# A change to a kernel

A Trainium2 kernel in raw Bass. Each change is traced through the code before it is run; then its result is given, and at the end why.

## The inputs

From the reference program:

~~~python
kernel_name = 'mk_adaln_ffn_d2_seqx_r4_058f0b'
~~~

The reference program's inputs, by name, type and shape:

~~~text
x: float32 [32, 64, 1024]
itok_B_0_7: int32 [32]
itok_B_78_3631: int32 [32]
L0_cond_W: float32 [1024, 1024]
L0_cond_Wr: float32 [8, 1024]
L0_cond_A: float32 [8, 16, 1024]
L0_cond_B: float32 [8, 1024, 16]
L0_ffn_Wq: float32 [64, 1024]
L0_ffn_Wr: float32 [48, 64]
L0_ffn_aux_keys: float32 [256, 64]
L0_ffn_aux_values: float32 [256, 1024]
L0_ffn_Wvd: float32 [64, 1024]
L0_ffn_Wvu: float32 [1024, 64]
L0_ffn_Wu1: float32 [256, 1024]
L0_ffn_bu1: float32 [256]
L0_ffn_Wu2: float32 [1, 256]
L0_ffn_bu2: float32 [1]
L0_ffn_gate_w1: float32 []
L0_ffn_gate_bias: float32 []
L0_ffn_log_rel: float32 [256]
L1_cond_log_dt: float32 [64]
L1_cond_C: float32 [64, 64, 2]
L1_cond_log_A_real: float32 [64, 64]
L1_cond_A_imag: float32 [64, 64]
L1_cond_D: float32 [64]
L1_ffn_c1_w: float32 [16, 1024]
L1_ffn_c2_w: float32 [3584, 16]
L1_ffn_w1: float32 [3584, 1024]
L1_ffn_w2t: float32 [3584, 1024]
~~~

## The kernel

This version passes the check below. Parts that the changes do not touch are left out, as marked.

~~~python
from contextlib import ExitStack
import numpy as np
import concourse.bass as bass
from concourse import mybir
F32 = mybir.dt.float32
F16 = mybir.dt.float16
I32 = mybir.dt.int32
ALU = mybir.AluOpType
ACT = mybir.ActivationFunctionType
AX_X = mybir.AxisListType.X
P = 128
B, H, L = 32, 64, 1024
TOK = B * H
KT = L // P
GT = 512
NG = TOK // GT
TPG = GT // P
BPT = P // H
HPG = H // NG
NE, RK = 8, 16
BOT, RD, NS = 64, 48, 256
# ... lines 22 to 26 left out
CI = 4
# ... lines 28 to 30 left out
PAIR = 2 * P
STEP = 2
NT = TOK // P
SPC = NT // STEP
ST = STEP * P
# ... lines 36 to 39 left out
S_W = 64.0
# ... lines 41 to 45 left out
C_TB, C_TA, C_POS, C_EXP, C_PHA, C_PHB, C_SGN, C_ONE, C_E64, C_ID = 0, 32, 64, 72, 80, 81, 82, 83, 84, 85
# ... lines 47 to 61 left out
class Arena:
    def __init__(self, region, words):
        self.region, self.words, self.at = region, words, 0
    def take(self, shape, dt=F32, parts=P):
        n = int(np.prod(shape))
        words = n if dt != F16 else (n + 1) // 2
        words = (words + 7) // 8 * 8
        ap = self.region[0:parts, self.at:self.at + words]
        if dt != F32:
            ap = ap.bitcast(dt)
        ap = ap[:, 0:n]
        self.at += words
        assert self.at <= self.words, (self.at, self.words)
        if len(shape) == 2:
            ap = ap.rearrange("p (a b) -> p a b", a=shape[0])
        elif len(shape) == 3:
            ap = ap.rearrange("p (a b c) -> p a b c", a=shape[0], b=shape[1])
        return ap
def build(nc, xT, WT, WrT, AT, BT, WqT, Wr, Wr2T, keysT, valuesT, WvdT, WvuT, Wu1T, bu1, Wu2, bu2, gate_w1,
          gate_bias, log_rel, log_dt, Cri, lar, aim, Dh, c1P, c2T, w1L, w2, ids, lens, consts, out):
    with ExitStack() as ctx:
        def sem(name):
            return ctx.enter_context(nc.semaphore(name))
        OUT = ctx.enter_context(nc.sbuf_tensor("OUT", [P, KT, TOK], F32))
        XF = ctx.enter_context(nc.sbuf_tensor("XF", [P, KT * TOK], F32))
        WORDS = 20440
        AR = ctx.enter_context(nc.sbuf_tensor("AR", [P, WORDS], F32))
        PS = ctx.enter_context(nc.psum_tensor("PS", [P, 8, 512], F32))
        PSH = PS[:, :, :].bitcast(F16)
        kp = [nc.dram_tensor(n, (H, KROWS), F16).ap() for n in ("taps_hi", "taps_lo")]
        xr = Arena(XF, KT * TOK)
        Wsp = [xr.take([KT, L], F16) for _ in range(2)]
        xsp = [xr.take([KT, GT], F16) for _ in range(2)]
        hsp = [xr.take([KT, GT], F16) for _ in range(2)]
        assert xr.at == KT * TOK
        xr = Arena(XF, KT * TOK)
# ... lines 98 to 105 stand in the diff
        Bsp = [a.take([L], F16) for _ in range(2)]
        Qsp = [a.take([KT, BOT + 1], F16) for _ in range(2)]
        Rsp = [a.take([KT, NE], F16) for _ in range(2)]
        h32 = a.take([2, GT])
        sq = a.take([GT])
        acc = a.take([GT])
        ones = sq[:, 0:P]
        gl = a.take([2, GT])
        Gx, gTs = gl[:, 0, :], gl[:, 1, :]
        hg32 = a.take([GT])
        kf = hg32[0:TA, :].rearrange("p (h b) -> p h b", h=HPG)
        hgsp = [a.take([GT], F16) for _ in range(2)]
# ... lines 118 to 124 stand in the diff
        mg = [a.take([HPG, TB]) for _ in range(2)]
        lrel = a.take([NS])
        small = a.take([20, SN])
        gts = a.take([7, TPG * NE])
        gs = a.take([6, TPG])
        st = a.take([3, TOK // P])
# ... lines 131 to 154 stand in the diff
        t_ = [small[:, 11 + i, :] for i in range(9)]
        f = Arena(AR, WORDS)
# ... lines 157 to 172 left out
        f2.at = w2_at
# ... lines 174 to 180 left out
        f2.at = m_at
        y32 = f2.take([2, KT * 2 * B])
# ... lines 183 to 189 stand in the diff
        s_xh = sem("x_hi_made")
        s_xl = sem("x_lo_made")
        s_pre = sem("prep_product")
        s_prev = sem("prep_evacuated")
        s_lg = sem("logits_ready")
        s_ha = sem("lora_down_ready")
        s_base = sem("h0_ready")
        s_d = sem("expert_gap_ready")
        s_ex = sem("expert_exp_ready")
        s_gx = sem("gates_spread")
        s_gT = sem("gates_turned")
        s_gTs = sem("gates_turned_in_sbuf")
        s_hg = sem("gated_down_ready")
        s_hgh = sem("gated_hi_made")
        s_hgl = sem("gated_lo_made")
        s_hev = sem("h0_in_sbuf")
        s_hh = sem("h0_hi_made")
        s_hl = sem("h0_lo_made")
        s_oadd = sem("h0_added_to_x")
        s_sq = sem("h0_squares_summed")
# ... lines 210 to 212 left out
        s_gl = sem("gelu_done")
        s_sc = sem("scores_ready")
        s_scr = sem("scores_read")
        s_t = sem("attention_masked")
        s_e = sem("attention_exp_done")
        s_st = sem("token_sums_ready")
        s_str = sem("token_sums_read")
        s_rexp = sem("state_exp_small")
        s_dsm = sem("state_reciprocal")
        s_ph = sem("state_phases_ready")
        s_phd = sem("state_waves_done")
        s_L = sem("state_factors_ready")
        s_k = sem("taps_ready")
        s_kc = sem("taps_split")
# ... lines 227 to 231 left out
        s_wvu = sem("Wvu_loaded")
# ... lines 233 to 237 left out
        s_gate = sem("gate_ready")
        s_ulp = sem("x1_lo_made_by_gpsimd")
# ... lines 240 to 242 left out
        s_out = sem("out_stored")
# ... lines 244 to 252 stand in the diff
        s_ul = sem("x1_lo_made")
# ... lines 254 to 257 left out
        s_y = sem("y_masked")
        s_yh = sem("y_hi_made")
        s_yl = sem("y_lo_made")
# ... lines 261 to 265 left out
        s_a1l = sem("rank_lo_made")
# ... lines 267 to 274 left out
        s_ml = sem("hidden_lo_made")
# ... lines 276 to 283 stand in the diff
        ]
# ... lines 285 to 290 left out
        u1v = Wu1T.rearrange("(k p) e -> p k e", p=P)
# ... lines 292 to 300 stand in the diff
            return v[:, :, bass.ds(h, n), :] if n > 1 else v[:, :, bass.ds(h, 1), :].rearrange("p k c b -> p k (c b)")
        def tok(g):
            return bass.ds(g * GT, GT)
        small_loads = [
# ... lines 305 to 311 left out
        for half in range(2):
            r = slice(SN * half, SN * half + SN)
            small_loads += [(logs[r, 1, :], lar), (aim_s[r, :], aim), (cr_s[r, :], Cri[0]), (ci_s[r, :], Cri[1])]
        small_loads += [(logs[:, 0, :], log_dt.partition_broadcast(P)), (Dall[TA - 1:TA, :], Dh)]
        fold_wr = ph[0][0:RD, 0:2, :].rearrange("p a b -> p (a b)")
# ... lines 317 to 323 stand in the diff
            (vT, valuesT.rearrange("(k p) n -> p k n", p=P)), (vdT, WvdT.rearrange("(k p) e -> p k e", p=P)),
        ]
        NSM = len(small_loads)
        w1v = w1L.rearrange("t p c -> (t p) c")
        def w1_source(pair, q):
            return w1v[bass.ds(pair * P, P), q * 512:q * 512 + 512]
# ... lines 330 to 337 left out
        def chunk_pieces(s, phase, last=False):
# ... lines 339 to 359 left out
        def ring_slot(part, ring, at):
# ... lines 361 to 366 stand in the diff
            return bass.AP(tensor=src.tensor, offset=src.offset, ap=[[TB, TA], [1, TB]])
        block = ctx.enter_context(nc.Block())
        @block.sync
# ... lines 370 to 386 stand in the diff
                    for hh in range(HPG):
                        sp.dma_start(tap_rows(i, g, hh), ksp[i][:, hh, :]).then_inc(s_kst, 16)
            sp.wait_ge(s_kc, START + 2 * NG)
            for i in range(2):
# ... lines 391 to 397 stand in the diff
            sp.dma_start(id32, consts[:, C_ID:C_ID + P]).then_inc(s_lenl, 16)
            sp.wait_ge(s_kst, 32 + 32 * HPG * NG)
            def toeplitz(h, i):
                for j in range(2):
                    src = kp[j][bass.ds(h, 1), 0:L]
                    src = bass.AP(tensor=src.tensor, offset=src.offset, ap=[[1, P], [1, L]])
# ... lines 404 to 455 left out
        def _(pe):
            def mm3(dst, lhs, rhs, k, n, more=False):
                (lh, ll), (rh, rl) = lhs, rhs
# ... lines 459 to 535 stand in the diff
                mm.then_inc(s_k, 1)
                pe.wait_ge(s_sq, START + 2 * KT * g + 2 * KT)
# ... lines 538 to 578 stand in the diff
                    if i % 2 == 0:
                        pe.wait_ge(s_y, START + 4 * q)
                    pe.wait_ge(s_tp[i % 4], 32 * (2 * q + i // 4 + 1))
                    bank = PS[:, pair, :].rearrange("p (i c b) -> p i c b", i=KT, c=2)
                    for d in range(KT):
                        dst = bank[:, d:KT, i % 2, :]
# ... lines 585 to 588 left out
                        mm = pe.matmul(dst, tl, uh, start=False, stop=(d == KT - 1))
# ... lines 590 to 684 left out
        def _(act):
            act.wait_ge(s_pz, 2)
            for dst, src in small_loads:
# ... lines 688 to 713 stand in the diff
                act.activation(gTs, PS[:, 4, :], ACT.Copy).then_inc(s_gTs, 1)
                act.wait_ge(s_hg, g + 1)
                act.activation(hgsp[0], hg32, ACT.Copy).then_inc(s_hgh, 1)
                for o in range(KT):
# ... lines 718 to 734 stand in the diff
                for n in range(2):
                    act.wait_ge(s_u, 2 * g + n + 1)
                    act.activation(gl[:, n, :], PS[:, 6 + n, :], ACT.Gelu_apprx_tanh, bias=bu1s[:, n:n + 1]).then_inc(s_gl, 1)
# ... lines 738 to 761 stand in the diff
            act.wait_ge(s_lenl, 48)
            act.activation(idF, id32, ACT.Copy).then_inc(s_idf, 1)
            act.activation(len_f, len_i, ACT.Copy).then_inc(s_lenf, 1)
# ... lines 765 to 846 left out
        def _(dve):
            done = [0]
            def step(ins):
                ins.then_inc(s_dve, 1)
                done[0] += 1
# ... lines 852 to 865 stand in the diff
            done[0] = 1
            dve.wait_ge(s_small, 16 * NSM)
            step(dve.tensor_copy(ids_f, ids_i))
            step(dve.tensor_tensor(b5, cst[:, C_EXP:C_EXP + NE].unsqueeze(1).broadcast_to([P, TOK // P, NE]),
                                   ids_f.unsqueeze(2).broadcast_to([P, TOK // P, NE]), ALU.is_equal))
# ... lines 871 to 877 stand in the diff
            def wide(ap, n):
# ... lines 879 to 882 left out
            def group(g, last=False):
# ... lines 884 to 914 left out
                dve.tensor_tensor(hgsp[1], hg32, hgsp[0], ALU.subtract).then_inc(s_hgl, 1)
                for o in range(KT):
                    dve.wait_ge(s_hh, KT * g + o + 1)
# ... lines 918 to 924 stand in the diff
                    dve.tensor_tensor(SA.rearrange("p (a n) -> p a n", a=2), PS[:, 1 + 3 * (t % 2), :].rearrange("p (a n) -> p a n", a=2),
                                      lrel.unsqueeze(1).broadcast_to([P, 2, NS]), ALU.add).then_inc(s_scr, 1)
                    dve.wait_ge(s_scr, START + TPG * g + t + 1)
                    step(dve.max(v8, SA[:, 0:NS]))
                    dve.wait_ge(s_e, START + TPG * g + t)
                    step(dve.match_replace(tm, v8, SA[:, 0:NS], -3.0e38))
# ... lines 931 to 936 stand in the diff
                step(dve.scalar_tensor_tensor(out=kf[:, :, TB - 1], in0=Dall[:, bass.ds(g * HPG, HPG)], scalar=S_W,
                                              in1=kf[:, :, TB - 1], op0=ALU.mult, op1=ALU.add))
# ... lines 939 to 947 stand in the diff
            dve.wait_ge(s_sq, START + 2 * KT * NG)
# ... lines 949 to 951 left out
            dve.scalar_tensor_tensor(out=gate[:, 1, :], in0=st[:, 1, :], scalar=1.0 / L, in1=gate[:, 1, :], op0=ALU.mult,
                                     op1=ALU.subtract).then_inc(s_var, 1)
# ... lines 954 to 960 stand in the diff
            step(dve.tensor_scalar(gate[:, 5, :], gate[:, 5, :], 0.0, 5.0, ALU.max, ALU.min))
            step(dve.tensor_scalar(gate[:, 6, :], gate[:, 5, :], -0.5, 1.0 / 1.5, ALU.add, ALU.mult))
            dve.tensor_scalar(gate[:, 6, :], gate[:, 6, :], 0.0, 1.0, ALU.max, ALU.min).then_inc(s_un, 1)
            dve.wait_ge(s_sg, 1)
            step(dve.tensor_scalar(gate[:, 8, :], gate[:, 7, :], 0.05, None, ALU.is_ge))
# ... lines 966 to 983 stand in the diff
            dve.wait_ge(s_lenf, 1)
            dve.wait_ge(s_aux, KT * NG)
# ... lines 986 to 1114 left out
        def _(pool):
            done = [0]
            def step(ins):
                ins.then_inc(s_pool, 1)
                done[0] += 1
                pool.wait_ge(s_pool, done[0])
# ... lines 1121 to 1186 left out
            def group(g):
                hs = bass.ds(g * HPG, HPG)
                def head(x):
                    return x[:, hs].unsqueeze(2).broadcast_to([P, HPG, TB])
                def ramp(at):
                    return cst[:, at:at + TB].unsqueeze(1).broadcast_to([P, HPG, TB])
                E2, EA, EB = ph
                tt(E2, head(th_s), ramp(C_TB), ALU.mult)
                ts(E2, E2, cst[:, C_PHA:C_PHA + 1], 0.0, ALU.add, ALU.add)
                fraction(E2, E2, mg[0])
                tt(EA, head(th_s), ramp(C_TA), ALU.mult)
                ts(EB, EA, cst[:, C_PHB:C_PHB + 1], 0.0, ALU.add, ALU.add)
                ts(EA, EA, cst[:, C_PHA:C_PHA + 1], 0.0, ALU.add, ALU.add)
                fraction(EB, EB, mg[0])
                fraction(EA, EA, mg[0])
                tt(mg[1], head(R_s), ramp(C_TA), ALU.mult)
                pool.tensor_tensor(mg[0], head(R_s), ramp(C_TB), ALU.mult).then_inc(s_ph, 1)
                for o in range(KT):
                    pool.wait_ge(s_hev, START + KT * g + o + 1)
                    pool.wait_ge(s_sq, START + 2 * (KT * g + o))
                    if o == 0:
                        pool.wait_ge(s_st, g)
                        pool.tensor_tensor(acc, h32[:, 0, :], h32[:, 0, :], ALU.mult).then_inc(s_sq, 2)
                        continue
                    pool.tensor_tensor(sq, h32[:, o % 2, :], h32[:, o % 2, :], ALU.mult).then_inc(s_sq, 1)
                    pool.wait_ge(s_sq, START + 2 * (KT * g + o) + 1)
                    pool.tensor_tensor(acc, acc, sq, ALU.add).then_inc(s_sq, 1)
                pool.wait_ge(s_phd, 5 * g + 5)
                tt(E2, E2, mg[0], ALU.mult)
                tt(EA, EA, mg[1], ALU.mult)
                tt(EB, EB, mg[1], ALU.mult)
                tt(EA, EA, head(s1_s), ALU.mult)
                tt(EB, EB, head(s2_s), ALU.mult)
                pool.tensor_tensor(EA, EA, EB, ALU.add).then_inc(s_L, 1)
                pool.wait_ge(s_k, g + 1)
# ... lines 1222 to 1228 stand in the diff
def kernel(**inputs):
# ... lines 1230 to 1283 left out
~~~

## The check

Each version is built for the chip and then run in the instruction-level simulator with its race detector on. The run must end, and the outputs must be finite and agree with the reference within bounds. A version can fail by a data race, a semaphore race, a deadlock, NaN or inf, wrong values, a read of memory that it has not written, or a refusal by the build. The simulator fills memory that was never written with NaN and refuses most reads of bytes that still belong to an earlier tile.

## Change 1, to the kernel above

~~~diff
--- before.py
+++ after.py
@@ -98,8 +98,12 @@
         fsp = [xr.take([KT, TOK], F16) for _ in range(2)]
         a = Arena(AR, WORDS)
         cst = a.take([C_N])
-        e_all = a.take([TOK // P, NS])
-        stage = [e_all[:, 4 * i:4 * i + 4, :].rearrange("p a b -> p (a b)") for i in range(2)]
+        stage = [a.take([L]) for _ in range(4)]
+        e_g = stage[0].rearrange("p (t n) -> p t n", t=TPG)
+        eT = stage[1].rearrange("p (n t) -> p n t", n=2)
+        z_at = a.at - 2 * L
+        z_all = AR[:, z_at:z_at + TOK]
+        zsp = stage[0].bitcast(F16).rearrange("p (g t) -> p g t", g=NG)
         u1_at = a.at
         U1 = [a.take([KT, UH], F16) for _ in range(2)]
         Asp = [a.take([KT, P], F16) for _ in range(2)]
@@ -118,7 +122,7 @@
         ksp = [a.take([HPG, TB], F16, TA) for _ in range(2)]
         qT = a.take([GT])
         MK = a.take([2 * NS])
-        AV = a.take([2, BOT])
+        AV = a.take([2, 2 * BOT])
         SA = a.take([2 * NS])
         tm = a.take([NS])
         ph = [a.take([HPG, TB]) for _ in range(3)]
@@ -131,24 +135,21 @@
         seall = a.take([TOK // P])
         nm = a.take([2])
         v8 = a.take([8])
-        b5 = a.take([TOK // P, NE])
-        gate = a.take([12, TOK // P])
+        gate = a.take([12, NT])
+        b5 = gate[:, 0:NE, :].rearrange("p a b -> p (a b)").rearrange("p (t e) -> p t e", t=NT)
+        zpad = gate[:, NE:12, :].rearrange("p a b -> p (a b)").bitcast(F16)
         scal = a.take([8])
         bu1s = a.take([2])
         wu2s = a.take([2])
         ids_i = tm[:, 0:TOK // P].bitcast(I32)
         ids_f = tm[:, TOK // P:2 * TOK // P]
-        zpad = a.take([P], F16)
         Dall = a.take([H], F32, TA)
         c = Arena(AR, WORDS)
         c.at = u1_at
-        wvu = c.take([L])
-        zT = c.take([GT])
-        c = Arena(AR, WORDS)
-        c.at = u1_at + 2048
-        eT = c.take([2, GT])
-        eg = c.take([2, NS])
+        wvu32 = c.take([L])
+        wvu = [c.take([L], F16) for _ in range(2)]
         ident = cst[:, C_ID:C_ID + P]
+        diag = [x.rearrange("p (t c) -> p t c", t=TPG) for x in (gl[:, 0, :], gl[:, 1, :], MK, SA)]
         logs, exps = small[:, 0:2, :], small[:, 2:4, :]
         dt_s, are_s = exps[:, 0, :], exps[:, 1, :]
         aim_s, cr_s, ci_s, R_s, th_s, s1_s, s2_s = (small[:, i, :] for i in range(4, 11))
@@ -183,7 +184,8 @@
         f2.at = mk_at
         ymask = f2.take([KT, 2 * B])
         s_x = sem("x_loaded")
-        s_stage = [sem("stage0_loaded"), sem("stage1_loaded")]
+        s_xp = [sem(f"x_piece{i}_loaded") for i in range(KT // 2)]
+        s_stage = [sem(f"stage{i}_loaded") for i in range(4)]
         s_shi = sem("stage_hi_made")
         s_slo = sem("stage_lo_made")
         s_small = sem("small_loaded")
@@ -244,9 +246,15 @@
         s_gsum = sem("log_var_summed")
         s_eT = sem("attention_turned")
         s_eTs = sem("attention_turned_in_sbuf")
-        s_eg = sem("attention_gated")
+        s_dg = sem("gates_on_diagonal")
+        s_gb = sem("gates_spread_over_partitions")
+        s_zg = sem("memory_gated")
+        s_zh = sem("memory_hi_made")
+        s_zl = sem("memory_lo_made")
+        s_wh = sem("Wvu_hi_made")
+        s_wl = sem("Wvu_lo_made")
         s_z = sem("memory_read")
-        s_zTs = sem("memory_in_sbuf")
+        s_zc = sem("memory_reading_copied")
         s_aux = sem("memory_out_ready")
         s_x1 = sem("x1_ready")
         s_uh = sem("x1_hi_made")
@@ -276,8 +284,7 @@
         s_o = sem("ffn_out_ready")
         s_oa = sem("ffn_out_added")
         START = 2
-        from_start = [s_str, s_scr, s_hev, s_kc, s_gl, s_oadd, s_sq, s_zTs, s_x1, s_z, s_eTs, s_eT, s_y, s_yh, s_yl, s_a1l,
-                    s_oa, s_o, s_e]
+        from_start = [s_str, s_scr, s_hev, s_kc, s_gl, s_oadd, s_sq, s_x1, s_y, s_yh, s_yl, s_a1l, s_oa, s_o, s_e]
         pieces = [
             (Rsp[0], Rsp[1], WrT.rearrange("(k p) e -> p k e", p=P), [KT, NE], S_R),
             (Asp[0], Asp[1], AT.rearrange("(k p) e -> p k e", p=P), [KT, P], S_W),
@@ -292,9 +299,14 @@
         pieces += [(U1[0][:, 4 * i:4 * i + 4, :], U1[1][:, 4 * i:4 * i + 4, :], u1v[:, 4 * i:4 * i + 4, :], [4, UH], 1.0)
                    for i in range(2)]
         NPC = len(pieces)
-        N_A, N_W, N_ALL = 2, 2 + KT, NPC
+        N_A = 2
+        XP = KT // 2
+        BANK0 = [2, 3, 5, 6, 7, 2, 3, 5]
+        WIDE = 5
+        def h_bank(o, is_first):
+            return BANK0[o] if is_first else 2 + o % 2
         def staged(n, shape):
-            s = stage[n % 2][:, 0:int(np.prod(shape))]
+            s = stage[n % 4][:, 0:int(np.prod(shape))]
             return s.rearrange("p (a b) -> p a b", a=shape[0]) if len(shape) == 2 else s
         def head_of(x, h, n):
             v = x.rearrange("p k (b h) -> p k h b", h=H)
@@ -317,7 +329,7 @@
         fold_wr2 = ph[0][0:BOT, 2:4, :].rearrange("p a b -> p (a b)")[:, 0:RD]
         fold_keys = ph[0][0:BOT, 4:12, :].rearrange("p a b -> p (a b)")
         fold_rk = ph[1][0:RD, 0:8, :].rearrange("p a b -> p (a b)")
-        vT = e_all[:, 8:16, :]
+        vT = OUT[:, :, 3 * GT:3 * GT + NS]
         vdT = gl.rearrange("p a b -> p (a b)")[:, 0:KT * BOT].rearrange("p (k e) -> p k e", k=KT)
         small_loads += [
             (fold_wr, Wr), (fold_wr2, Wr2T), (fold_keys, keysT),
@@ -361,6 +373,7 @@
             flat = w1_flat(part) if ring == 1 else w2r[part].rearrange("p a b -> p (a b)")
             return flat[:, at:at + 512]
         POOL_DEN, POOL_HALF = 31, 34
+        PREV = 5
         KST_FIRST, KST_GROUP = 32, 32 * HPG
         def tap_rows(i, g, hh):
             src = kp[i][bass.ds(g * HPG + hh, 1), 0:L]
@@ -370,17 +383,20 @@
         def _(sp):
             xv = xT.rearrange("(k p) t -> p k t", p=P)
             ov = out.rearrange("(k p) t -> p k t", p=P)
-            sp.dma_start(OUT[:, :, 0:GT], xv[:, :, 0:GT]).then_inc(s_x, 16)
             for n, (hi, lo, src, shape, _) in enumerate(pieces):
-                if n >= 2:
-                    sp.wait_ge(s_shi, n - 1)
-                    sp.wait_ge(s_slo, n - 1)
-                sp.dma_start(staged(n, shape), src).then_inc(s_stage[n % 2], 16)
+                if N_A <= n < N_A + KT and n % 2 == 0:
+                    k = n - N_A
+                    sp.dma_start(OUT[:, k:k + 2, 0:GT], xv[:, k:k + 2, 0:GT]).then_inc(s_xp[k // 2], 16)
+                if n >= 4:
+                    sp.wait_ge(s_shi, n - 3)
+                    sp.wait_ge(s_slo, n - 3)
+                sp.dma_start(staged(n, shape), src).then_inc(s_stage[n % 4], 16)
             sp.wait_ge(s_pz, 2)
             for i in range(2):
                 sp.dma_start(kp[i][:, L:KROWS], zpad[0:H, :]).then_inc(s_kst, 16)
+            sp.wait_ge(s_pre, 2)
             with sp.Fori(0, NG - 1) as g:
-                sp.wait_ge(s_x, g * 16 + 16)
+                sp.wait_ge(s_xh, XP + g)
                 sp.dma_start(OUT[:, :, tok(g + 1)], xv[:, :, tok(g + 1)]).then_inc(s_x, 16)
                 sp.wait_ge(s_kc, START + 2 * g + 2)
                 for i in range(2):
@@ -391,7 +407,8 @@
                 for hh in range(HPG):
                     sp.dma_start(tap_rows(i, NG - 1, hh), ksp[i][:, hh, :]).then_inc(s_kst, 16)
             sp.wait_ge(s_u, 2 * NG)
-            sp.dma_start(wvu[0:BOT, :], WvuT).then_inc(s_wvu, 16)
+            for i in range(2):
+                sp.dma_start(wvu32[BOT * i:BOT * i + BOT, :], WvuT).then_inc(s_wvu, 16)
             sp.wait_ge(s_aux, KT * NG)
             sp.dma_start(len_i, lens.partition_broadcast(P)).then_inc(s_lenl, 16)
             sp.dma_start(posF, consts[:, C_POS:C_POS + KT], allow_slow_non_contiguous=True).then_inc(s_lenl, 16)
@@ -459,77 +476,125 @@
                 pe.matmul(dst, lh, rh, start=(k == 0), stop=False)
                 pe.matmul(dst, lh, rl, start=False, stop=False)
                 return pe.matmul(dst, ll, rh, start=False, stop=(k == n - 1 and not more))
-            pe.wait_ge(s_small, 16 * NSM)
-            pe.matmul(PS[0:RD, 0, 0:NS], fold_wr2, fold_keys, start=True, stop=True).then_inc(s_pre, 1)
-            for n in range(2):
-                for k in range(KT):
-                    mm = pe.matmul(PS[:, 1, BOT * n:BOT * n + BOT], vT[:, k, n * P:n * P + P], vdT[:, k, :],
-                                   start=(k == 0), stop=(k == KT - 1))
-            mm.then_inc(s_pre, 1)
-            pe.wait_ge(s_prev, 1)
-            pe.matmul(PS[0:BOT, 2, 0:NS], fold_wr, fold_rk, start=True, stop=True).then_inc(s_pre, 1)
-            pe.wait_ge(s_prev, 4)
-            def group(g):
-                pe.wait_ge(s_xh, g + 1)
-                pe.wait_ge(s_xl, g + 1)
-                pe.wait_ge(s_shi, N_A)
-                pe.wait_ge(s_slo, N_A)
-                pe.wait_ge(s_str, START + g)
+            def fold():
+                pe.wait_ge(s_small, 16 * NSM)
+                pe.matmul(PS[0:RD, 4, 0:NS], fold_wr2, fold_keys, start=True, stop=True).then_inc(s_pre, 1)
+                for n in range(2):
+                    for k in range(KT):
+                        mm = pe.matmul(PS[:, 1, BOT * n:BOT * n + BOT], vT[:, k, n * P:n * P + P], vdT[:, k, :],
+                                       start=(k == 0), stop=(k == KT - 1))
+                mm.then_inc(s_pre, 1)
+                pe.wait_ge(s_prev, 1)
+                pe.matmul(PS[0:BOT, 4, 0:NS], fold_wr, fold_rk, start=True, stop=True).then_inc(s_pre, 1)
+                pe.wait_ge(s_prev, PREV)
+            def read_memory(g):
                 for t in range(TPG):
-                    for k in range(KT):
-                        mm = mm3(PS[:, 0, NE * t:NE * t + NE], [x[:, k, t * P:t * P + P] for x in xsp],
-                                 [w[:, k, :] for w in Rsp], k, KT)
-                mm.then_inc(s_lg, 1)
-                pe.wait_ge(s_scr, START + TPG * g)
-                for k in range(KT):
-                    mm = mm3(PS[:, 1, :], [w[:, k, :] for w in Asp], [x[:, k, :] for x in xsp], k, KT)
-                mm.then_inc(s_ha, 1)
-                def base(o):
-                    for k in range(KT):
-                        mm3(PS[:, 2 + o % 2, :], [w[:, k, o * P:o * P + P] for w in Wsp],
+                    pe.wait_ge(s_e, START + TPG * g + t + 1)
+                    if t == 2:
+                        pe.wait_ge(s_eTs, 2 * g + 1)
+                    for n in range(2):
+                        at = ((t % 2) * 2 + n) * P
+                        mm = pe.transpose(PS[:, 6, at:at + P], e_g[:, t, n * P:n * P + P], ident)
+                    if t % 2:
+                        mm.then_inc(s_eT, 1)
+                pe.wait_ge(s_eTs, 2 * g + 2)
+                for n in range(2):
+                    mm = pe.matmul(PS[:, 5, :], AV[:, n, :], eT[:, n, :], start=(n == 0), stop=(n == 1))
+                mm.then_inc(s_z, 1)
+            def group(g, is_first=False):
+                def x_split(k):
+                    if is_first and k % 2 == 0:
+                        pe.wait_ge(s_xh, k // 2 + 1)
+                        pe.wait_ge(s_xl, k // 2 + 1)
+                def base(o, ks=range(KT)):
+                    for k in ks:
+                        mm3(PS[:, h_bank(o, is_first), :], [w[:, k, o * P:o * P + P] for w in Wsp],
                             [x[:, k, :] for x in xsp], k, KT, more=True)
                 def lora(o):
+                    dst = PS[:, h_bank(o, is_first), :]
                     (bh, bl), (gh, gl_) = [w[:, o * P:o * P + P] for w in Bsp], hgsp
-                    pe.matmul(PS[:, 2 + o % 2, :], bh, gh, start=False, stop=False)
-                    pe.matmul(PS[:, 2 + o % 2, :], bh, gl_, start=False, stop=False)
-                    pe.matmul(PS[:, 2 + o % 2, :], bl, gh, start=False, stop=True).then_inc(s_base, 1)
-                pe.wait_ge(s_shi, N_W)
-                pe.wait_ge(s_slo, N_W)
-                pe.wait_ge(s_hev, START + KT * g)
-                base(0)
-                pe.wait_ge(s_gx, g + 1)
-                for t in range(TPG):
-                    mm = pe.transpose(PS[:, 4, t * P:t * P + P], Gx[:, t * P:t * P + P], ident)
-                mm.then_inc(s_gT, 1)
-                base(1)
-                pe.wait_ge(s_hgh, g + 1)
-                pe.wait_ge(s_hgl, g + 1)
-                pe.wait_ge(s_shi, NPC)
-                pe.wait_ge(s_slo, NPC)
-                lora(0)
-                lora(1)
-                for o in range(2, KT):
-                    pe.wait_ge(s_hev, START + KT * g + o - 1)
-                    base(o)
-                    lora(o)
+                    pe.matmul(dst, bh, gh, start=False, stop=False)
+                    pe.matmul(dst, bh, gl_, start=False, stop=False)
+                    pe.matmul(dst, bl, gh, start=False, stop=True).then_inc(s_base, 1)
+                def logits():
+                    for t in range(TPG):
+                        for k in range(KT):
+                            mm = mm3(PS[:, 0, NE * t:NE * t + NE], [x[:, k, t * P:t * P + P] for x in xsp],
+                                     [w[:, k, :] for w in Rsp], k, KT)
+                    mm.then_inc(s_lg, 1)
+                def down(ks=range(KT)):
+                    for k in ks:
+                        mm = mm3(PS[:, 1, :], [w[:, k, :] for w in Asp], [x[:, k, :] for x in xsp], k, KT)
+                    if k == KT - 1:
+                        mm.then_inc(s_ha, 1)
+                def turn_gates():
+                    pe.wait_ge(s_gx, g + 1)
+                    for t in range(TPG):
+                        mm = pe.transpose(PS[:, 4, t * P:t * P + P], Gx[:, t * P:t * P + P], ident)
+                    mm.then_inc(s_gT, 1)
+                if is_first:
+                    pe.wait_ge(s_shi, N_A)
+                    pe.wait_ge(s_slo, N_A)
+                    for k in range(KT):
+                        x_split(k)
+                        down([k])
+                        if k == KT - 1:
+                            logits()
+                        pe.wait_ge(s_shi, N_A + k + 1)
+                        pe.wait_ge(s_slo, N_A + k + 1)
+                        for o in range(WIDE):
+                            base(o, [k])
+                    pe.wait_ge(s_shi, NPC)
+                    pe.wait_ge(s_slo, NPC)
+                    turn_gates()
+                    pe.wait_ge(s_hgh, g + 1)
+                    pe.wait_ge(s_hgl, g + 1)
+                    for o in range(WIDE):
+                        lora(o)
+                    for o in range(WIDE, KT):
+                        pe.wait_ge(s_hev, START + o - WIDE + 1)
+                        base(o)
+                        lora(o)
+                    fold()
+                else:
+                    pe.wait_ge(s_xh, XP + g)
+                    pe.wait_ge(s_xl, XP + g)
+                    logits()
+                    pe.wait_ge(s_scr, START + TPG * g)
+                    down()
+                    for o in range(KT):
+                        pe.wait_ge(s_hev, START + KT * g + o - 1)
+                        base(o)
+                        if o == 0:
+                            turn_gates()
+                            continue
+                        if o == 1:
+                            pe.wait_ge(s_hgh, g + 1)
+                            pe.wait_ge(s_hgl, g + 1)
+                            lora(0)
+                        lora(o)
+                        if o == 2:
+                            pe.wait_ge(s_str, START + g)
+                            pe.wait_ge(s_kc, START + 2 * g)
+                            read_memory(g - 1)
                 pe.wait_ge(s_one, 1)
-                pe.wait_ge(s_hh, KT * g + KT)
-                pe.wait_ge(s_hl, KT * g + KT)
-                pe.wait_ge(s_kc, START + 2 * g)
+                pe.wait_ge(s_zc, g)
                 for k in range(KT):
+                    pe.wait_ge(s_hh, KT * g + k + 1)
+                    pe.wait_ge(s_hl, KT * g + k + 1)
                     mm = mm3(PS[0:BOT + 1, 5, :], [w[:, k, :] for w in Qsp], [x[:, k, :] for x in hsp], k, KT)
                 mm.then_inc(s_q, 1)
-                pe.wait_ge(s_gl, START + 2 * g)
                 for n in range(2):
                     for k in range(KT):
                         mm = mm3(PS[:, 6 + n, :], [w[:, k, n * P:n * P + P] for w in U1], [x[:, k, :] for x in hsp], k, KT)
                     mm.then_inc(s_u, 1)
                 pe.wait_ge(s_qT, g + 1)
-                for t in range(TPG):
-                    if t >= 2:
-                        pe.wait_ge(s_scr, START + TPG * g + t - 1)
+                def scores(t):
+                    pe.wait_ge(s_scr, START + TPG * g + t - 1)
                     pe.matmul(PS[:, 1 + 3 * (t % 2), :], qT[0:BOT, t * P:t * P + P], MK[0:BOT, :],
                               start=True, stop=True).then_inc(s_sc, 1)
+                scores(0)
+                scores(1)
                 pe.wait_ge(s_L, g + 1)
                 for h in range(HPG):
                     mm = pe.matmul(PS[0:TA, 5, h * TB:h * TB + TB], ph[1][:, h, :], ph[0][:, h, :], start=True, stop=True)
@@ -538,41 +603,39 @@
                 pe.wait_ge(s_gl, START + 2 * g + 2)
                 for t in range(TPG):
                     c = slice(t * P, t * P + P)
-                    pe.matmul(PS[:, 0, 64 + t:65 + t], qT[0:BOT + 1, c], cst[0:BOT + 1, C_E64:C_E64 + 1], start=True, stop=True)
-                    pe.matmul(PS[:, 0, 68 + t:69 + t], acc[:, c], cst[:, C_ONE:C_ONE + 1], start=True, stop=True)
-                    pe.matmul(PS[:, 0, 72 + t:73 + t], gl[:, 0, c], wu2s[:, 0:1], start=True, stop=False)
-                    mm = pe.matmul(PS[:, 0, 72 + t:73 + t], gl[:, 1, c], wu2s[:, 1:2], start=False, stop=True)
+                    pe.matmul(PS[:, 6, t:t + 1], qT[0:BOT + 1, c], cst[0:BOT + 1, C_E64:C_E64 + 1], start=True, stop=True)
+                    pe.matmul(PS[:, 6, 4 + t:5 + t], acc[:, c], cst[:, C_ONE:C_ONE + 1], start=True, stop=True)
+                    pe.matmul(PS[:, 6, 8 + t:9 + t], gl[:, 0, c], wu2s[:, 0:1], start=True, stop=False)
+                    mm = pe.matmul(PS[:, 6, 8 + t:9 + t], gl[:, 1, c], wu2s[:, 1:2], start=False, stop=True)
                 mm.then_inc(s_st, 1)
-            with pe.Fori(0, NG - 1) as g:
+                scores(2)
+                scores(3)
+            group(0, is_first=True)
+            with pe.Fori(1, NG - 1) as g:
                 group(g)
             group(NG - 1)
+            pe.wait_ge(s_str, START + NG)
+            pe.wait_ge(s_kc, START + 2 * NG)
+            read_memory(NG - 1)
             pe.wait_ge(s_lvs, 1)
-            pe.matmul(PS[:, 0, 0:1], ones, gate[:, 3, 0:1], start=True, stop=True).then_inc(s_gsum, 1)
-            pe.wait_ge(s_wvu, 16)
-            pe.wait_ge(s_e, START + NG * TPG)
-            pe.wait_ge(s_gate, 1)
-            def mix(g):
-                for t in range(TPG):
-                    pe.wait_ge(s_eg, TPG * g + t + 1)
-                    pe.wait_ge(s_eTs, START + TPG * g + t - 1)
-                    for n in range(2):
-                        mm = pe.transpose(PS[:, t % 2, n * P:n * P + P], eg[:, t % 2, n * P:n * P + P], ident)
-                    mm.then_inc(s_eT, 1)
-                pe.wait_ge(s_eTs, START + TPG * g + TPG)
-                pe.wait_ge(s_zTs, START + g)
-                for n in range(2):
-                    mm = pe.matmul(PS[0:BOT, 4, :], AV[:, n, :], eT[:, n, :], start=(n == 0), stop=(n == 1))
-                mm.then_inc(s_z, 1)
-                pe.wait_ge(s_zTs, START + g + 1)
+            pe.matmul(PS[:, 7, 0:1], ones, gate[:, 3, 0:1], start=True, stop=True).then_inc(s_gsum, 1)
+            for g in range(NG):
+                pe.wait_ge(s_dg, g + 1)
+                pe.matmul(PS[:, g, :], ones, diag[g].rearrange("p t c -> p (t c)"), start=True, stop=True).then_inc(s_gb, 1)
+            pe.wait_ge(s_wh, 1)
+            pe.wait_ge(s_wl, 1)
+            with pe.Fori(0, NG) as g:
+                pe.wait_ge(s_zh, g + 1)
+                pe.wait_ge(s_zl, g + 1)
                 for o in range(KT):
                     pe.wait_ge(s_x1, START + KT * g + o - 1)
-                    pe.matmul(PS[:, 6 + o % 2, :], wvu[0:BOT, o * P:o * P + P], zT[0:BOT, :],
-                              start=True, stop=True).then_inc(s_aux, 1)
-            with pe.Fori(0, NG) as g:
-                mix(g)
+                    z = zsp[:, bass.ds(g, 1), :].rearrange("p a t -> p (a t)")
+                    pe.matmul(PS[:, 6 + o % 2, :], wvu[0][:, o * P:o * P + P], z, start=True, stop=False)
+                    pe.matmul(PS[:, 6 + o % 2, :], wvu[1][0:BOT, o * P:o * P + P], z[0:BOT, :], start=False, stop=True)\
+                      .then_inc(s_aux, 1)
             pe.wait_ge(s_uh, KT * NG)
-            pe.wait_ge(s_ul, KT * NG // 2)
-            pe.wait_ge(s_ulp, KT * NG // 2)
+            pe.wait_ge(s_ul, KT * NG // 4)
+            pe.wait_ge(s_ulp, 3 * KT * NG // 4)
             with pe.Fori(0, H // 8) as q:
                 for i in range(8):
                     pair = i // 2
@@ -688,26 +751,37 @@
                 act.dma_start(dst, src, allow_slow_non_contiguous=True).then_inc(s_small, 16)
             def hi_piece(n):
                 hi, _, _, shape, scale = pieces[n]
-                act.wait_ge(s_stage[n % 2], 16 * (n // 2 + 1))
+                act.wait_ge(s_stage[n % 4], 16 * (n // 4 + 1))
                 act.activation(hi, staged(n, shape), ACT.Copy, scale=scale).then_inc(s_shi, 1)
-            act.wait_ge(s_x, 16)
-            act.activation(xsp[0], OUT[:, :, 0:GT], ACT.Copy).then_inc(s_xh, 1)
             hi_piece(0)
             hi_piece(1)
-            act.wait_ge(s_small, 16 * NSM)
-            act.wait_ge(s_pre, 1)
-            act.activation(fold_rk, PS[0:RD, 0, 0:NS], ACT.Copy).then_inc(s_prev, 1)
-            act.activation(MK[0:BOT, NS:2 * NS], fold_keys, ACT.Copy, scale=BOT ** -0.5).then_inc(s_prev, 1)
-            act.wait_ge(s_pre, 2)
-            act.activation(AV.rearrange("p a b -> p (a b)"), PS[:, 1, 0:2 * BOT], ACT.Copy).then_inc(s_prev, 1)
-            act.wait_ge(s_pre, 3)
-            act.activation(MK[0:BOT, 0:NS], PS[0:BOT, 2, 0:NS], ACT.Copy, scale=RD ** -0.5).then_inc(s_prev, 1)
+            for n in range(N_A, NPC):
+                if n < N_A + KT and n % 2 == 0:
+                    k = n - N_A
+                    act.wait_ge(s_xp[k // 2], 16)
+                    act.activation(xsp[0][:, k:k + 2, :], OUT[:, k:k + 2, 0:GT], ACT.Copy).then_inc(s_xh, 1)
+                hi_piece(n)
             act.wait_ge(s_pool, POOL_HALF)
             act.activation(t_[1], t_[1], ACT.Sin, scale=TWO_PI).then_inc(s_rexp, 1)
             act.activation(t_[2], t_[2], ACT.Sin, scale=TWO_PI / 2).then_inc(s_rexp, 1)
-            for n in range(2, NPC):
-                hi_piece(n)
-            def group(g, last=False):
+            def folded():
+                act.wait_ge(s_pre, 1)
+                act.activation(fold_rk, PS[0:RD, 4, 0:NS], ACT.Copy).then_inc(s_prev, 1)
+                act.activation(MK[0:BOT, NS:2 * NS], fold_keys, ACT.Copy, scale=BOT ** -0.5).then_inc(s_prev, 1)
+                act.wait_ge(s_pre, 2)
+                for i in range(2):
+                    act.activation(AV[:, :, BOT * i:BOT * i + BOT], PS[:, 1, 0:2 * BOT].rearrange("p (n c) -> p n c", n=2),
+                                   ACT.Copy).then_inc(s_prev, 1)
+                act.wait_ge(s_pre, 3)
+                act.activation(MK[0:BOT, 0:NS], PS[0:BOT, 4, 0:NS], ACT.Copy, scale=RD ** -0.5).then_inc(s_prev, 1)
+            def turned_memory(g, half):
+                act.wait_ge(s_eT, 2 * g + half + 1)
+                act.activation(eT[:, :, half * 2 * P:half * 2 * P + 2 * P].rearrange("p n (t c) -> p n t c", t=2),
+                               PS[:, 6, :].rearrange("p (t n c) -> p n t c", t=2, n=2), ACT.Copy).then_inc(s_eTs, 1)
+            def reading(g):
+                act.wait_ge(s_z, g + 1)
+                act.activation(z_all[:, bass.ds(g * GT, GT)], PS[:, 5, :], ACT.Copy).then_inc(s_zc, 1)
+            def group(g, is_first=False, last=False):
                 act.wait_ge(s_d, g + 1)
                 act.activation(gs[:, 3, :], gs[:, 2, :], ACT.Exp).then_inc(s_ex, 1)
                 act.wait_ge(s_gT, g + 1)
@@ -718,17 +792,24 @@
                     act.wait_ge(s_base, KT * g + o + 1)
                     act.wait_ge(s_oadd, START + KT * g + o - 1)
                     act.wait_ge(s_sq, START + 2 * (KT * g + o - 1))
-                    act.activation(h32[:, o % 2, :], PS[:, 2 + o % 2, :], ACT.Copy, scale=1.0 / S_W).then_inc(s_hev, 1)
+                    act.activation(h32[:, o % 2, :], PS[:, h_bank(o, is_first), :], ACT.Copy, scale=1.0 / S_W).then_inc(s_hev, 1)
                     act.wait_ge(s_hev, START + KT * g + o + 1)
                     act.activation(hsp[0][:, o, :], h32[:, o % 2, :], ACT.Copy).then_inc(s_hh, 1)
+                    if not is_first and o in (1, 2, 3):
+                        if o < 3:
+                            turned_memory(g - 1, o - 1)
+                        else:
+                            reading(g - 1)
                     if o == 4:
                         act.wait_ge(s_ph, g + 1)
                         for i in range(3):
                             act.activation(ph[i], ph[i], ACT.Sin, scale=TWO_PI).then_inc(s_phd, 1)
                         for i in range(2):
                             act.activation(mg[i], mg[i], ACT.Exp).then_inc(s_phd, 1)
+                if is_first:
+                    folded()
                 if not last:
-                    act.wait_ge(s_x, 16 * g + 32)
+                    act.wait_ge(s_x, 16 * g + 16)
                     act.activation(xsp[0], OUT[:, :, tok(g + 1)], ACT.Copy).then_inc(s_xh, 1)
                 act.wait_ge(s_q, g + 1)
                 act.activation(qT[0:BOT + 1, :], PS[0:BOT + 1, 5, :], ACT.Copy).then_inc(s_qT, 1)
@@ -738,24 +819,29 @@
                 for t in range(TPG):
                     act.wait_ge(s_t, TPG * g + t + 1)
                     at = bass.ds(TPG * g + t, 1)
-                    act.activation(e_all[:, at, :].rearrange("p a b -> p (a b)"), tm, ACT.Exp, bias=nm[:, t % 2:t % 2 + 1],
+                    act.activation(e_g[:, t, :], tm, ACT.Exp, bias=nm[:, t % 2:t % 2 + 1],
                                    accum_out=seall[:, at]).then_inc(s_e, 1)
-            with act.Fori(0, NG - 1) as g:
+            group(0, is_first=True)
+            with act.Fori(1, NG - 1) as g:
                 group(g)
             group(NG - 1, last=True)
+            for half in range(2):
+                turned_memory(NG - 1, half)
+            reading(NG - 1)
+            act.wait_ge(s_wvu, 32)
+            act.activation(wvu[0], wvu32, ACT.Copy, scale=S_W).then_inc(s_wh, 1)
             act.wait_ge(s_var, 1)
             act.activation(gate[:, 2, :], gate[:, 1, :], ACT.Ln, bias=1.0).then_inc(s_lv, 1)
             act.activation(gate[:, 4, :], st[:, 2, :], ACT.Sigmoid, bias=scal[:, 0:1]).then_inc(s_lv, 1)
             act.wait_ge(s_un, 1)
             act.activation(gate[:, 7, :], gate[:, 6, :], ACT.Sigmoid, bias=scal[:, 2:3], scale=scal[:, 1:2]).then_inc(s_sg, 1)
+            def high_memory(g):
+                act.wait_ge(s_zg, g + 1)
+                act.activation(zsp[:, bass.ds(g, 1), :].rearrange("p a t -> p (a t)"), z_all[:, bass.ds(g * GT, GT)],
+                               ACT.Copy).then_inc(s_zh, 1)
+            for g in range(NG):
+                high_memory(g)
             with act.Fori(0, NG) as g:
-                for t in range(TPG):
-                    act.wait_ge(s_eT, START + TPG * g + t + 1)
-                    act.wait_ge(s_z, START + g)
-                    act.activation(eT[:, :, t * P:t * P + P], PS[:, t % 2, 0:2 * P].rearrange("p (n c) -> p n c", n=2),
-                                   ACT.Copy).then_inc(s_eTs, 1)
-                act.wait_ge(s_z, START + g + 1)
-                act.activation(zT[0:BOT, :], PS[0:BOT, 4, :], ACT.Copy).then_inc(s_zTs, 1)
                 for o in range(KT):
                     act.wait_ge(s_x1, START + KT * g + o + 1)
                     act.activation(fsp[0][:, o, tok(g)], OUT[:, o, tok(g)], ACT.Copy).then_inc(s_uh, 1)
@@ -852,14 +938,17 @@
                 dve.wait_ge(s_dve, done[0])
             dve.memset(zpad, 0.0).then_inc(s_pz, 1)
             dve.memset(Dall, 0.0).then_inc(s_pz, 1)
-            dve.wait_ge(s_xh, 1)
-            dve.tensor_tensor(xsp[1], OUT[:, :, 0:GT], xsp[0], ALU.subtract).then_inc(s_xl, 1)
             def lo_piece(n):
                 hi, lo, _, shape, scale = pieces[n]
                 dve.wait_ge(s_shi, n + 1)
                 dve.scalar_tensor_tensor(out=lo, in0=staged(n, shape), scalar=scale, in1=hi, op0=ALU.mult,
                                          op1=ALU.subtract).then_inc(s_slo, 1)
-            for n in range(2):
+            for n in range(N_A + KT):
+                if n >= N_A and n % 2 == 0:
+                    k = n - N_A
+                    dve.wait_ge(s_xh, k // 2 + 1)
+                    dve.tensor_tensor(xsp[1][:, k:k + 2, :], OUT[:, k:k + 2, 0:GT], xsp[0][:, k:k + 2, :], ALU.subtract)\
+                       .then_inc(s_xl, 1)
                 lo_piece(n)
             dve.memset(Qsp[0][:, :, BOT:BOT + 1], 1.0).then_inc(s_dve, 1)
             dve.memset(Qsp[1][:, :, BOT:BOT + 1], 0.0).then_inc(s_one, 1)
@@ -871,7 +960,7 @@
             step(dve.tensor_scalar(b5, b5, 5.0, None, ALU.mult))
             dve.wait_ge(s_pool, POOL_DEN)
             dve.reciprocal(t_[0], t_[0]).then_inc(s_dsm, 1)
-            for n in range(2, NPC):
+            for n in range(N_A + KT, NPC):
                 lo_piece(n)
             def t8(i):
                 return gts[:, i, :].rearrange("p (t e) -> p t e", t=TPG)
@@ -918,7 +1007,7 @@
                     dve.tensor_tensor(hsp[1][:, o, :], h32[:, o % 2, :], hsp[0][:, o, :], ALU.subtract).then_inc(s_hl, 1)
                     dve.tensor_tensor(OUT[:, o, tok(g)], OUT[:, o, tok(g)], h32[:, o % 2, :], ALU.add).then_inc(s_oadd, 1)
                 if not last:
-                    dve.wait_ge(s_xh, g + 2)
+                    dve.wait_ge(s_xh, XP + g + 1)
                     dve.tensor_tensor(xsp[1], OUT[:, :, tok(g + 1)], xsp[0], ALU.subtract).then_inc(s_xl, 1)
                 for t in range(TPG):
                     dve.wait_ge(s_sc, TPG * g + t + 1)
@@ -931,6 +1020,9 @@
                     step(dve.tensor_tensor(tm, tm, SA[:, 0:NS], ALU.is_equal))
                     step(dve.scalar_tensor_tensor(out=tm, in0=tm, scalar=-BIG, in1=SA[:, NS:2 * NS], op0=ALU.mult, op1=ALU.add))
                     dve.tensor_reduce(nm[:, t % 2:t % 2 + 1], tm, AX_X, ALU.max, negate=True).then_inc(s_t, 1)
+                dve.wait_ge(s_st, g + 1)
+                dve.tensor_copy(st[:, :, bass.ds(TPG * g, TPG)], PS[:, 6, 0:3 * TPG].rearrange("p (a t) -> p a t", a=3))\
+                   .then_inc(s_str, 1)
                 dve.wait_ge(s_k, g + 1)
                 dve.wait_ge(s_kst, KST_FIRST + g * KST_GROUP)
                 step(dve.tensor_scalar(kf, PS[0:TA, 5, :].rearrange("p (h b) -> p h b", h=HPG), 2.0 * S_W, None, ALU.mult))
@@ -939,9 +1031,6 @@
                 dve.tensor_copy(ksp[0], kf).then_inc(s_kc, 1)
                 dve.wait_ge(s_kc, START + 2 * g + 1)
                 dve.tensor_tensor(ksp[1], kf, ksp[0], ALU.subtract).then_inc(s_kc, 1)
-                dve.wait_ge(s_st, g + 1)
-                dve.tensor_copy(st[:, :, bass.ds(TPG * g, TPG)], PS[:, 0, 64:64 + 3 * TPG].rearrange("p (a t) -> p a t", a=3))\
-                   .then_inc(s_str, 1)
             for g in range(NG):
                 group(g, last=(g == NG - 1))
             dve.wait_ge(s_str, START + NG)
@@ -954,7 +1043,7 @@
             dve.wait_ge(s_lv, 2)
             dve.tensor_reduce(gate[:, 3, 0:1], gate[:, 2, :], AX_X, ALU.add).then_inc(s_lvs, 1)
             dve.wait_ge(s_gsum, 1)
-            step(dve.tensor_scalar(gate[:, 3, 1:2], PS[:, 0, 0:1], 1.0 / TOK, 1e-6, ALU.mult, ALU.add))
+            step(dve.tensor_scalar(gate[:, 3, 1:2], PS[:, 7, 0:1], 1.0 / TOK, 1e-6, ALU.mult, ALU.add))
             step(dve.reciprocal(gate[:, 3, 2:3], gate[:, 3, 1:2]))
             step(dve.tensor_scalar(gate[:, 5, :], gate[:, 2, :], gate[:, 3, 2:3], 0.5, ALU.mult, ALU.mult))
             step(dve.scalar_tensor_tensor(out=gate[:, 5, :], in0=gate[:, 4, :], scalar=2.5, in1=gate[:, 5, :], op0=ALU.mult, op1=ALU.add))
@@ -966,18 +1055,28 @@
             step(dve.tensor_tensor(gate[:, 8, :], gate[:, 8, :], gate[:, 7, :], ALU.mult))
             dve.wait_ge(s_e, START + NG * TPG)
             step(dve.reciprocal(gate[:, 9, :], seall))
-            dve.tensor_tensor(gate[:, 10, :], gate[:, 8, :], gate[:, 9, :], ALU.mult).then_inc(s_gate, 1)
-            dve.wait_ge(s_gate, 1)
+            step(dve.tensor_tensor(gate[:, 10, :], gate[:, 8, :], gate[:, 9, :], ALU.mult))
+            for g in range(NG):
+                dve.tensor_tensor(diag[g], ident.unsqueeze(1).broadcast_to([P, TPG, P]),
+                                  gate[:, 10, TPG * g:TPG * g + TPG].unsqueeze(2).broadcast_to([P, TPG, P]), ALU.mult)\
+                   .then_inc(s_dg, 1)
+            dve.wait_ge(s_wh, 1)
+            dve.scalar_tensor_tensor(out=wvu[1][0:BOT, :], in0=wvu32[0:BOT, :], scalar=S_W, in1=wvu[0][0:BOT, :], op0=ALU.mult,
+                                     op1=ALU.subtract).then_inc(s_wl, 1)
+            for g in range(NG):
+                dve.wait_ge(s_gb, g + 1)
+                dve.wait_ge(s_zc, g + 1)
+                z = z_all[:, g * GT:g * GT + GT]
+                dve.tensor_tensor(z, z, PS[:, g, :], ALU.mult).then_inc(s_zg, 1)
+                dve.wait_ge(s_zh, g + 1)
+                dve.wait_ge(s_zg, g + 1)
+                dve.tensor_tensor(zsp[BOT:2 * BOT, g, :], z[BOT:2 * BOT, :], zsp[BOT:2 * BOT, g, :], ALU.subtract).then_inc(s_zl, 1)
             with dve.Fori(0, NG) as g:
-                for t in range(TPG):
-                    dve.wait_ge(s_eT, START + TPG * g + t - 1)
-                    at = bass.ds(TPG * g + t, 1)
-                    dve.tensor_scalar(eg[:, t % 2, :], e_all[:, at, :].rearrange("p a b -> p (a b)"), gate[:, 10, at], None,
-                                      ALU.mult).then_inc(s_eg, 1)
                 for o in range(KT):
                     dve.wait_ge(s_aux, KT * g + o + 1)
-                    dve.tensor_tensor(OUT[:, o, tok(g)], OUT[:, o, tok(g)], PS[:, 6 + o % 2, :], ALU.add).then_inc(s_x1, 1)
-                    if o % 2 == 0:
+                    dve.scalar_tensor_tensor(out=OUT[:, o, tok(g)], in0=PS[:, 6 + o % 2, :], scalar=1.0 / S_W, in1=OUT[:, o, tok(g)],
+                                             op0=ALU.mult, op1=ALU.add).then_inc(s_x1, 1)
+                    if o % 4 == 0:
                         dve.wait_ge(s_uh, KT * g + o + 1)
                         dve.tensor_tensor(fsp[1][:, o, tok(g)], OUT[:, o, tok(g)], fsp[0][:, o, tok(g)], ALU.subtract)\
                            .then_inc(s_ul, 1)
@@ -1222,7 +1321,7 @@
             for g in range(NG):
                 group(g)
             for g in range(NG):
-                for o in range(1, KT, 2):
+                for o in (x for x in range(KT) if x % 4):
                     pool.wait_ge(s_uh, KT * g + o + 1)
                     pool.tensor_tensor(fsp[1][:, o, tok(g)], OUT[:, o, tok(g)], fsp[0][:, o, tok(g)], ALU.subtract)\
                         .then_inc(s_ulp, 1)
~~~

### Trace

1. Hunks in order.
- Arena: four `stage` buffers replace `e_all`; `e_g` and `zsp` lie on stage 0, `eT` on stage 1, `z_all` on stages 2 and 3.
- `AV` doubles in width, `b5` and `zpad` move into `gate`, `wvu32`/`wvu` are at `u1_at`, and `diag` uses gl, MK and SA.
- Semaphores: `s_xp`, four `s_stage`, `s_dg`, `s_gb`, `s_zg`, `s_zh`, `s_zl`, `s_wh`, `s_wl`, `s_zc`.
- `vT` moves into OUT columns 1536 to 1791; `h_bank` gives group 0 banks 2, 3, 5, 6, 7.
- SP: x arrives in pairs of k, with a wait on `s_pre` 2 before the later x loads.
- PE: the three prep products become `fold()`, called after group 0's h0 work; `read_memory` runs inside the next group; token sums go to bank 6.
- ACT: evacuation of the preps becomes `folded()`, after group 0's o loop; attention turning and reading are added.
- DVE: split pieces are reordered, `s_str` precedes the taps, and the gate is applied to z.
- Pool: low x1 parts for three of every four o.

2. Space and views. Stage 0 is 1024 words: `e_g` is 4*256 and `zsp` is 4*512 halves, both exact. `z_at = a.at - 2 * L` is the start of stage 2, and TOK = 2048 words fill stages 2 and 3. `b5` needs 16*8 = 128 words, which `gate[:, 0:8, :]` supplies; `zpad` has 4*16 words = 128 halves, and `zpad[0:H, :]` is still 128 wide. Nothing overflows among these.

3. Could staging now deadlock? Load n >= 4 waits `s_shi` and `s_slo` at n-3, and `s_stage[n % 4]` is awaited at 16*(n//4+1): piece 4 waits 32 on stage 0, piece 9 waits 48 on stage 1. DVE makes low pieces 0 to 9 and then waits POOL_DEN = 31 before the rest. ACT reaches its POOL_HALF = 34 wait only after all pieces. Count 31 comes before 34, so DVE's need does not depend on ACT's Sin in the printed lines. The pool code that reaches 31 is left out. Nothing printed closes a cycle here.

4. X pairs. SP issues pair k before W piece N_A+k; ACT waits `s_xp[k // 2]` at 16 and increments `s_xh`; DVE waits `s_xh` k//2+1 and increments `s_xl`. That makes XP = 4 for group 0, and group g waits XP+g. SP's `s_xh >= XP + g` before loading group g+1 keeps no needed OUT bytes in danger, because the token ranges are separate. `vT` in group 3's columns is protected by `pe`'s second `s_pre` and SP's `s_pre` 2 wait.

5. Is every source of `fold()` still intact when it now runs? `fold_wr`, `fold_wr2` and `fold_keys` are views of `ph[0]`, `fold_rk` of `ph[1]`, and `vdT` of the first KT*BOT = 512 words of gl, exactly `gl[:, 0, :]`. All these definitions are unchanged, while `Gx = gl[:, 0, :]` and the pool's `E2, EA, EB = ph`. Formerly PE did the products and waited `s_prev` 4 before any group 0 logits.

6. gl first. In group 0 PE runs `turn_gates()`, which waits `s_gx` 1 and transposes all four 128-column parts of Gx. Only then does `fold()` multiply `vT` by `vdT`. Gx has been rewritten by then, so AV receives products with gates instead of Wvd. That access is ordered by `s_gx`; the values are wrong.

7. ph next, pool side. Pool's group 0 writes E2, EA, EB at its start. Its first square increments `s_sq` by 2. ACT at o = 2 waits `s_sq` START+2 before its evacuation, and PE's `base(7)` waits `s_hev` START+3. Thus, if pool is not held elsewhere, the ramp writes precede `fold()` and destroy `fold_wr2` and `fold_keys` by an ordered path.

8. Is ACT's Sin on ph ordered against `fold()`? ACT at o == 4 waits `s_ph` 1 and runs `act.activation(ph[i], ph[i], ACT.Sin, ...)`. To reach it ACT needs `s_base` 5, which PE gives through `lora(4)`, before `fold()`. PE's last hev wait is START+3, met after o = 2. No wait puts Sin on `ph[0]` before PE's read of `fold_wr2`, nor that read before Sin: the fold's `s_pre` is awaited only in `folded()`, after the o loop. Two engines, one writing, same bytes, no order: a data race.

9. A second case on `ph[1]`. ACT's `folded()` writes `fold_rk` after `s_pre` 1. Pool, after `s_hev` of the last o and `s_phd` 5, runs `tt(EA, EA, mg[1], ALU.mult)` on the same partitions and columns. `s_phd` reached 5 at o == 4, before `folded()`, so nothing orders these two writes. PE's read of `fold_rk` and pool's writes collide as well.

10. Could a left-out pool line wait on `s_prev` before group 0? Then ACT at o = 2 would wait for `s_sq`, pool for `s_prev`, and `s_prev` is incremented only in `folded()` after that loop: a deadlock. Earlier the order also came without such a line, since ACT raised `s_rexp` after all its `s_prev` copies. The pool lines before its group are left out, so the printed lines do not decide. The removed order is not replaced in any printed line.

11. Remaining places. `read_memory` writes bank 6 after `s_str` START+g and bank 5 after `s_kc` START+2g, and `reading` is awaited by `s_zc` g before the q product in bank 5. `turned_memory` half 0 at o = 1 lets PE reuse bank 6 at t = 2 through `s_eTs`. The gated z copy waits `s_zc` and `s_gb`, and the subtraction waits `s_zh`. The memory matmul uses z rows 0 to 127 as high plus low with `wvu[0]`, and the low weights with z rows 0 to 63: a sound three-term product.

12. Forecast: the delayed fold reads buffers that group 0 already uses. The unordered accesses of ph by ACT, PE and pool come first as a data race. A hidden pool wait would turn this into a deadlock, and the overwritten `vdT` would give wrong values if neither were reported.

Verdict before the run: it fails with a data race (chance of passing: 4 in 100).

### Result

The version failed with a data race.

~~~text
RaceCondition: Single-core race (core 0)
READ(AR) without proper synchronization with prior op WRITE(AR) which is Activation instruction #58, but this READ is only synchronized with Activation instructions through #52.
Prior Instruction I-10920 : ACT Activation wait:S[state_phases_ready]>=1 out=[dt.float32@AR_set+15656:[[20440, 128], [1, 512]]] in=[dt.float32@AR_set+15656:[[20440, 128], [1, 512]], 0, 6.283185, 0] func=ActivationFunctionType.Sin  update:S[state_waves_done]++1
Current Instruction I-1522 :  PE Matmult wait:S[small_loaded]>=384 out=[dt.float32@PS_set+2048:[[4096, 48], [1, 256]]] in=[dt.float32@AR_set+15784:[[20440, 64], [1, 256]], dt.float32@AR_set+15720:[[20440, 64], [1, 48]]] start_tensor_calc=True stop_tensor_calc=True tile_size=(64, 64) tile_position=(0, 0)  update:S[prep_product]++1
~~~

## Trying a fix

Step 8 found it: PE I-1522 reads `fold_keys` at AR 15784 (256 words) inside `ph[0]` (15656, 512 words), where ACT's Sin I-10920 writes. Steps 6, 7 and 9 hold too. All five operands need undisturbed space; OUT's later token columns keep the late fold.

~~~diff
--- before.py
+++ after.py
@@ -326,10 +326,10 @@
             small_loads += [(logs[r, 1, :], lar), (aim_s[r, :], aim), (cr_s[r, :], Cri[0]), (ci_s[r, :], Cri[1])]
         small_loads += [(logs[:, 0, :], log_dt.partition_broadcast(P)), (Dall[TA - 1:TA, :], Dh)]
-        fold_wr = ph[0][0:RD, 0:2, :].rearrange("p a b -> p (a b)")
-        fold_wr2 = ph[0][0:BOT, 2:4, :].rearrange("p a b -> p (a b)")[:, 0:RD]
-        fold_keys = ph[0][0:BOT, 4:12, :].rearrange("p a b -> p (a b)")
-        fold_rk = ph[1][0:RD, 0:8, :].rearrange("p a b -> p (a b)")
+        fold_wr = OUT[0:RD, 0, 2 * GT:2 * GT + BOT]
+        fold_wr2 = OUT[0:BOT, 1, 2 * GT:2 * GT + RD]
+        fold_keys = OUT[0:BOT, 2, 2 * GT:2 * GT + NS]
+        fold_rk = OUT[0:RD, 3, 2 * GT:2 * GT + NS]
         vT = OUT[:, :, 3 * GT:3 * GT + NS]
-        vdT = gl.rearrange("p a b -> p (a b)")[:, 0:KT * BOT].rearrange("p (k e) -> p k e", k=KT)
+        vdT = OUT[:, :, 3 * GT + NS:3 * GT + NS + BOT]
         small_loads += [
             (fold_wr, Wr), (fold_wr2, Wr2T), (fold_keys, keysT),
~~~

Group 2's x load waits `s_xh` 5, which ACT gives only after `folded()`, so all three products and copies precede it; group 3's load comes later still. `vdT` ends at column 1856 of 2048, beside `vT`, and the four fold views take separate k rows. Counts and waits are unchanged. The remaining risk is a second fault after the fold, in the new memory reading or in left-out lines, which this run never reached. Chance of passing: 83 in 100.

The patched version passed the check.

The pass confirms that moving all five operands clears the reported race. It bears out the forecast's guard for the group 2 columns, but does not test steps 6, 7 and 9 one by one, and the patched version was not run on a chip. This cures the fault: `fold()` stays late, no wait is added, and no part of the change or overlap is given up. The printed lines show no further place to mend.

## Why change 1 failed

Engines run in parallel and only semaphores order them, so a write that is meant to follow a read of the same bytes must be ordered after it. The architecture overview, a page of the Trainium skill, states that engines synchronize only through semaphores and that unsynchronized access to the same memory is a hazard. The message reports such a pair in the order in which the run met it: Sin's write first, then PE's read. Before the change, PE's `pe.wait_ge(s_prev, 4)` and ACT's copies stood ahead of group 0. On a chip, harm is likely (not run): pool's E2 overwrites `fold_wr2` and `fold_keys` before the fold.

The trace in hindsight. Step 8 decided it and names the very pair, Sin against PE's read of `fold_wr2`.

One phrase there is false: `s_pre` "is awaited only in `folded()`". SP also has `sp.wait_ge(s_pre, 2)`, as step 4 had said. That wait does not hold Sin, so the finding stands.

Step 10 rested on left-out pool lines. The first result settles it: Sin ran, with `s_ph` met, before the fold, so no hidden pool wait on `s_prev` caused a deadlock.

The further faults of steps 6, 7 and 9 were not reported. The patched version has none of them, since no fold source is left in `gl` or `ph`.

To carry over. When a one-time setup computation is moved later, list every buffer its sources alias and check that each engine's first new write to those bytes is ordered after the moved reads, directly or through other waits; where it is not, add that order or give the sources other bytes.
